# A change to a kernel

A Trainium2 kernel in raw Bass. Each change is traced through the code before it is run; then its result is given, and at the end why.

## The inputs

From the reference program:

~~~python
kernel_name = 'mk_adaln_d1_jaxref_r4_bb4f68'
~~~

The reference program's inputs, by name, type and shape:

~~~text
L0_attn_x: float32 [8, 2048, 256]
L0_attn_Wq: float32 [256, 1024]
L0_attn_Wk: float32 [256, 1024]
L0_attn_Wv: float32 [256, 1024]
L0_attn_Wo: float32 [1024, 256]
L0_attn_Wa: float32 [256, 16]
L0_attn_ba: float32 [16]
L0_ffn_gate_W: float32 [256, 8]
L0_ffn_gate_b: float32 [8]
L0_ffn_expert_W: float32 [8, 256, 256]
L0_ffn_expert_b: float32 [8, 256]
L0_c: float32 [8, 256]
L0_wmod: float32 [256, 1536]
~~~

## The kernel

This version passes the check below. Parts that the changes do not touch are left out, as marked.

~~~python
import concourse.bass as bass
from concourse import mybir
from contextlib import ExitStack
F32 = mybir.dt.float32
F32R = mybir.dt.float32r
ALU = mybir.AluOpType
ACT = mybir.ActivationFunctionType
AX_X = mybir.AxisListType.X
BATCH, SEQ, D = 8, 2048, 256
HEADS, DH = 16, 64
P_DIM = HEADS * DH
EXPERTS = 8
# ... lines 13 to 19 left out
CH = 128
NCH = 4
GT = CH * NCH
NG = BATCH * SEQ // GT
GPB = SEQ // GT
KT = D // 128
PAIRS = HEADS // 2
PT = P_DIM // 128
VW = DH + 1
LO = 32
ROWS = LO + HEADS
ROWS_A = 64
def after(eng, sem, count):
    if isinstance(count, int) and count <= 0:
        return
    eng.wait_ge(sem, count)
def exists(T):
    return not isinstance(T, int) or 0 <= T < NG
def unit(T, u, ahead):
    Tn, p = (T, u + ahead) if u + ahead < PAIRS else (T + 1, u + ahead - PAIRS)
    return Tn, p, Tn * PAIRS + p
# ... lines 41 to 50 left out
    for T in (-1, 0, 1):
# ... lines 52 to 57 left out
    for T in (NG - 2, NG - 1):
# ... lines 59 to 64 left out
    for T in range(GPB):
# ... lines 66 to 69 left out
    for T in range(NG - GPB, NG):
        group(T, T % GPB)
def adaln_block(nc, x, Wq, Wk, Wv, Wo, Wa, ba, gate_W, gate_b, expert_W, expert_b, c, wmod, out):
# ... lines 73 to 76 left out
    with ExitStack() as keep:
        mod = keep.enter_context(nc.sbuf_tensor("mod", [128, 4, KT, BATCH], F32))
        ident = keep.enter_context(nc.sbuf_tensor("ident", [128, 128], F32))
        bank = [keep.enter_context(nc.psum_tensor(f"bank{i}", [128, 512], F32)) for i in range(8)]
        attention_phase(nc, tokens, Wq, Wk, Wv, Wo, Wa, ba, c, wmod, x1_dram, gates_dram, mod, ident, bank)
        expert_phase(nc, x1_dram, gates_dram, gate_W, gate_b, expert_W, expert_b, out_tokens, mod, ident, bank)
def attention_phase(nc, tokens, Wq, Wk, Wv, Wo, Wa, ba, c, wmod, x1_dram, gates_dram, mod, ident, bank):
    with ExitStack() as ctx:
        def sb(name, shape, dt=F32):
            return ctx.enter_context(nc.sbuf_tensor(name, shape, dt))
        def sem(name):
            return ctx.enter_context(nc.semaphore(name))
# ... lines 89 to 91 left out
        wo_hi, wo_lo = (sb("wo_" + h, [128, PT, D], F32R) for h in ("hi", "lo"))
        wa = sb("wa", [128, KT, HEADS])
        ba2 = sb("ba2", [128, HEADS])
        ga = sb("ga", [128, BATCH, D])
        eye4 = sb("eye4", [128, NCH, CH])
        head_sel = sb("head_sel", [ROWS, HEADS, DH], F32R)
        head_sel32 = sb("head_sel32", [ROWS, HEADS])
        zero_row = sb("zero_row", [HEADS, CH])
# ... lines 100 to 104 left out
        x_res = sb("x_res", [128, NCH, D])
        xn = sb("xn", [128, NCH, D])
        stats = sb("stats", [128, NCH, 6])
        mean_var = sb("mean_var", [128, NCH, 2])
        var_eps = sb("var_eps", [128, NCH])
        rstd = sb("rstd", [128, NCH])
        h32 = sb("h32", [128, KT, GT])
        h_hi = [sb(f"h_hi{i}", [128, KT, GT], F32R) for i in range(2)]
        h_lo = [sb(f"h_lo{i}", [128, KT, GT], F32R) for i in range(2)]
        v_sb = sb("v_sb", [128, NCH, HEADS, VW])
        a_tok = sb("a_tok", [128, NCH, HEADS])
# ... lines 116 to 126 stand in the diff
        p_sb = sb("p_sb", [128, 2, 2, GT])
        kd_sb = sb("kd_sb", [128, NCH, 128])
        s_mid = sb("s_mid", [128, 2, NCH - 1, 2 * VW])
        carry = sb("carry", [128, 2, PAIRS, 2 * VW])
        den = sb("den", [128, 2, NCH])
        rden = sb("rden", [128, 2, NCH])
# ... lines 133 to 136 left out
        Q, K, SA, SB, KTR, NUM0, NUM1, DENSE = bank
        S = [SA, SB]
        U = [KTR[:, ch * 2 * VW:(ch + 1) * 2 * VW] for ch in range(NCH - 1)] + [NUM0[:, 0:2 * VW]]
        NUM = [NUM0, NUM1]
        wmod_loaded = sem("wmod_loaded"); small_loaded = sem("small_loaded"); w_loaded = [sem(f"w_loaded{i}") for i in range(5)]
        hi_split = sem("hi_split"); lo_split = sem("lo_split")
        consts_ready = sem("consts_ready"); carry_ready = sem("carry_ready"); ones_ready = sem("ones_ready"); fills = sem("fills")
        silu_e = sem("silu_e"); silu_step = sem("silu_step"); silu_ps = sem("silu_ps"); siluT_ready = sem("siluT_ready")
        mod_ps = sem("mod_ps"); mod_ready = sem("mod_ready"); gates_step = sem("gates_step")
        gates_stored = sem("gates_stored"); ga_loaded = sem("ga_loaded"); ba_ready = sem("ba_ready")
        x_loaded = sem("x_loaded"); res_loaded = sem("res_loaded"); x1_stored = sem("x1_stored")
        ln_step = sem("ln_step"); var_ready = sem("var_ready"); rstd_ready = sem("rstd_ready"); xn_ready = sem("xn_ready")
        hT_ps = sem("hT_ps"); h32_ready = sem("h32_ready"); h_hi_ready = sem("h_hi_ready"); h_lo_ready = sem("h_lo_ready")
        z_ps = sem("z_ps"); zb_ready = sem("zb_ready"); z_exp = sem("z_exp"); a_step = sem("a_step"); a_split = sem("a_split"); a_ready = sem("a_ready")
        arow_ps = sem("arow_ps"); az_ready = sem("az_ready")
        lam_step = sem("lam_step"); lam_hi_ready = sem("lam_hi_ready"); lam_ready = sem("lam_ready")
# ... lines 153 to 160 stand in the diff
        ktr_ps = sem("ktr_ps"); kd_ready = sem("kd_ready")
        u_ps = sem("u_ps"); state_step = sem("state_step"); entry_clamped = sem("entry_clamped")
        num_ps = sem("num_ps"); den_step = sem("den_step"); o_ready = sem("o_ready")
        oT_ps = sem("oT_ps"); oT_hi_ready = sem("oT_hi_ready"); oT_lo_ready = sem("oT_lo_ready")
        def wide(t, dims):
            return t.rearrange(f"p {dims} -> p ({dims})")
# ... lines 167 to 171 left out
        big_w = [(Wq, w_hi["wq"], w_lo["wq"], v_flat[:, 0:W]), (Wv, w_hi["wv"], w_lo["wv"], v_flat[:, W:2 * W]),
                 (Wk, w_hi["wk"], w_lo["wk"], p_flat[:, 0:W]),
                 (Wo[0:P_DIM // 2], wo_hi[:, 0:PT // 2, :], wo_lo[:, 0:PT // 2, :], wide(x_res[:, :, :], "c d")),
# ... lines 175 to 181 left out
        def _(sp):
# ... lines 183 to 186 left out
            for half in range(2):
                sp.dma_start(wmod_half[half], wm[:, :, half * 3 * D:(half + 1) * 3 * D]).then_inc(wmod_loaded, 16)
            sp.dma_start(x_in[:, :, :], tokens[0]).then_inc(x_loaded, 16)
            for n, (src, _, _, raw) in enumerate(big_w):
                if n == WK:
                    sp.wait_ge(mod_ps, 1)
                rows = src.rearrange("(k p) n -> p k n", p=128)
                sp.dma_start(raw.rearrange("p (k n) -> p k n", n=src.shape[1]), rows).then_inc(w_loaded[n], 16)
# ... lines 195 to 198 left out
            def step(T, s, u):
# ... lines 200 to 203 left out
                if u == 0 and exists(T):
                    if isinstance(T, int) and T == 0:
                        sp.wait_ge(lo_split, WO0 + 1)
                    after(sp, x1_stored, T * 16)
                    sp.dma_start(x_res[:, :, :], tokens[bass.ds(T, 1)].rearrange("g p c d -> (g p) c d"))\
                      .then_inc(res_loaded, 16)
# ... lines 210 to 216 left out
        def _(pool):
# ... lines 218 to 230 left out
            pool.affine_select(out=eye4[:, :, :], in_=eye4[:, :, :], compare_op=ALU.not_equal, fill=1.0, base=0,
                               pattern=[[0, NCH], [-1, CH]], channel_multiplier=1).then_inc(consts_ready, 1)
            pool.affine_select(out=head_sel32[:, :], in_=head_sel32[:, :], compare_op=ALU.not_equal, fill=1.0,
                               base=0, pattern=[[-1, HEADS]], channel_multiplier=1).then_inc(fills, 1)
            pool.wait_ge(fills, 6)
            pool.affine_select(out=head_sel32[:, :], in_=head_sel32[:, :], compare_op=ALU.not_equal, fill=1.0,
                               base=-LO, pattern=[[-1, HEADS]], channel_multiplier=1).then_inc(consts_ready, 1)
            pool.wait_ge(mod_ps, 1)
            pool.memset(carry[:, :, :, :], 0.0).then_inc(carry_ready, 1)
            def h_low(T, s, kt):
# ... lines 241 to 261 stand in the diff
                    pool.wait_ge(lo_split, WV + 1)
# ... lines 263 to 269 stand in the diff
            act.wait_ge(small_loaded, 16 * SMALL)
            act.activation(c_e, c_sb, ACT.Exp, scale=-1.0).then_inc(silu_e, 1)
            def split_weight(n):
                _, hi, _, raw = big_w[n]
                act.wait_ge(w_loaded[n], 16)
                act.activation(wide(hi[:, :, :], "k n"), raw, ACT.Copy).then_inc(hi_split, 1)
            def v_out(T, half, ch):
                act.wait_ge(v_ps, T * 8 + half * NCH + ch + 1)
                hs = half * (HEADS // 2)
                act.activation(v_sb[:, ch, hs:hs + HEADS // 2, 0:DH],
                               DENSE[:, :].rearrange("p (h d) -> p h d", d=DH), ACT.Copy).then_inc(v_ready, 1)
            def h_out(T, s, kt):
# ... lines 282 to 290 left out
                act.activation(h_hi[s][:, kt, :], h32[:, kt, :], ACT.Copy).then_inc(h_hi_ready, 1)
            def dense_out(T, s, u, part):
# ... lines 293 to 297 left out
                if job == "a":
                    act.wait_ge(arow_ps, of + 1)
                    after(act, abc_ps, ((of - 1) * PAIRS + PAIRS - 1) * 2)
                    act.activation(az[so][:, :, :].rearrange("r c i -> r (c i)"), DENSE[0:ROWS, :], ACT.Copy)\
                       .then_inc(az_ready, 1)
            def step(T, s, u):
                Tb, _, b = unit(T, u, 1)
                Ta, _, a = unit(T, u, 2)
                if exists(Tb):
                    act.wait_ge(decay_ready, 2 * b + 2)
                    act.wait_ge(ktr_ps, b + 1)
                    for ch in range(NCH):
                        for hd in range(2):
                            ins = act.activation(kd_sb[:, ch, hd * DH:(hd + 1) * DH],
                                                 KTR[:, ch * CH + hd * DH:ch * CH + (hd + 1) * DH], ACT.Copy,
                                                 scale=decay[:, hd, (ch + 1) * CH - 1:(ch + 1) * CH])
                    ins.then_inc(kd_ready, 1)
                if exists(Ta):
# ... lines 316 to 327 stand in the diff
                    act.wait_ge(zb_ready, T + 2)
                    act.activation(a_tok[:, :, :], a_tok[:, :, :], ACT.Exp, scale=-1.0).then_inc(z_exp, 1)
                dense_out(T, s, u, 1)
                if isinstance(T, int) and T == -1:
                    for n in SPLIT_AT.get(u, ()):
                        split_weight(n)
                if exists(T):
                    n = T * PAIRS + u
                    act.wait_ge(oT_ps, n + 1)
# ... lines 337 to 343 stand in the diff
        def _(pe):
            pe.wait_ge(consts_ready, 8)
            pe.wait_ge(silu_step, 3)
            for kt in range(KT):
                mm = pe.transpose(DENSE[:, kt * BATCH:(kt + 1) * BATCH], c_e[:, kt * 128:(kt + 1) * 128],
# ... lines 349 to 373 left out
            def project(Tn, sn, p, w, dst, done):
# ... lines 375 to 378 left out
            def h_job(T, kt):
                after(pe, v_ready, (T - 1) * 8 + 7 + kt)
# ... lines 381 to 423 left out
            def wo_job(T, j):
                if j == 0:
                    after(pe, v_ready, T * 8 + (12 if exists(T + 1) else 8))
                    pe.wait_ge(oT_lo_ready, T * PAIRS + PAIRS)
                    if isinstance(T, int) and T == 0:
                        pe.wait_ge(lo_split, WO1 + 1)
                else:
                    pe.wait_ge(wo_scaled, T * 2 + 1)
# ... lines 432 to 449 left out
            def step(T, s, u):
                n = T * PAIRS + u
                Tb, pb, b = unit(T, u, 1)
                Ta, pa, a = unit(T, u, 2)
                sa = s if u + 2 < PAIRS else 1 - s
                if exists(Tb):
                    pe.wait_ge(q_ready, b + 1)
                    pe.wait_ge(k_ready, b + 1)
                    pe.wait_ge(decay_ready, 2 * b + 2)
                    for ch in range(NCH):
                        tok = slice(ch * CH, (ch + 1) * CH)
                        for hd in range(2):
                            rows = slice(hd * DH, (hd + 1) * DH)
# ... lines 463 to 469 left out
                if exists(Ta):
                    pe.wait_ge(h_lo_ready, Ta * 2 + 2)
                    if isinstance(Ta, int) and a == 0:
                        pe.wait_ge(lo_split, WK + 1)
                    after(pe, qs_ready, a)
                    project(Ta, sa, pa, "wq", Q, q_ps)
                dense_job(T, s, u, 0)
                if exists(Ta):
                    pe.wait_ge(az_ready, Ta + 1)
                    after(pe, p_ready, 2 * a)
                    for hd in range(2):
                        hcol = head_sel[:, 2 * pa + hd, 0:1]
                        pe.matmul(S[hd][:, :], hcol.to_broadcast([ROWS, 128]),
                                  az[sa][:, :, :].rearrange("r c i -> r (c i)"),
                                  start=True, stop=True).then_inc(abc_ps, 1)
                    after(pe, oT_lo_ready, a - 2)
                    project(Ta, sa, pa, "wk", K, k_ps)
                def states(chunks):
                    for ch in chunks:
                        mm = pe.matmul(U[ch], kd_sb[:, ch, :], v_sb[:, ch, 2 * pb:2 * pb + 2, :], start=True, stop=True)
                    mm.then_inc(u_ps, 1)
                if exists(Tb):
                    pe.wait_ge(kd_ready, b + 1)
                    if isinstance(Tb, int) and b == 0:
                        pe.wait_ge(ones_ready, 1)
                    pe.wait_ge(v_ready, Tb * 8 + (NCH if pb < PAIRS // 2 else 2 * NCH))
                    states(range(NCH - 1))
                if exists(T):
# ... lines 498 to 500 left out
                    after(pe, o_ready, 2 * n)
                    for ch in range(NCH):
                        tok = slice(ch * CH, (ch + 1) * CH)
                        state = carry[:, s, u, :] if ch == 0 else s_mid[:, u % 2, ch - 1, :]
                        at = (ch % 2) * 2 * VW
                        num = NUM[ch // 2]
                        pe.matmul(num[:, at:at + 2 * VW], qs_sb[:, u % 2, tok], state, start=True, stop=False)
                        for hd in range(2):
                            mm = pe.matmul(num[:, at + hd * VW:at + (hd + 1) * VW], p_sb[:, u % 2, hd, tok],
                                           v_sb[:, ch, 2 * u + hd, :], start=False, stop=(hd == 1))
                        if ch % 2:
# ... lines 512 to 520 stand in the diff
                    for ch in (2 * half, 2 * half + 1):
                        mm = pe.transpose(K[:, ch * CH:(ch + 1) * CH], o_sb[:, ch, :], ident[:, :])
# ... lines 523 to 529 stand in the diff
                    states(range(NCH - 1, NCH))
                if exists(T):
                    transpose_o(1).then_inc(oT_ps, 1)
            attention_steps(pe, step)
        @block.vector
        def _(dve):
            dve.wait_ge(silu_e, 1)
            dve.tensor_scalar(c_e, c_e, 1.0, None, ALU.add).then_inc(silu_step, 1)
            dve.wait_ge(silu_step, 1)
            dve.reciprocal(c_e, c_e).then_inc(silu_step, 1)
            dve.wait_ge(silu_step, 2)
            dve.tensor_tensor(c_e, c_e, c_sb, ALU.mult).then_inc(silu_step, 1)
            dve.tensor_scalar(ba2[:, :], ba2[:, :], DECAY_BIAS_SHIFT, None, ALU.add).then_inc(ba_ready, 1)
            dve.wait_ge(silu_ps, 1)
            dve.tensor_copy(silu_t[:, :, :], DENSE[:, 0:KT * BATCH].rearrange("p (k b) -> p k b", b=BATCH))\
# ... lines 545 to 551 stand in the diff
            for m in range(MOD_A):
                dve.tensor_scalar(mod[:, m, :, :], mods[:, m, :, :], float(m % 2), None, ALU.add)\
                   .then_inc(mod_ready, 1)
            g_ps = SB[0:BATCH, :].rearrange("b (s d) -> b s d", s=2)
            dve.tensor_scalar(gates_sign, g_ps, 0.0, 2.0, ALU.is_ge, ALU.mult).then_inc(gates_step, 1)
            dve.tensor_scalar(gates, g_ps, -1.0, None, ALU.mult).then_inc(gates_step, 1)
# ... lines 558 to 560 left out
            dve.scalar_tensor_tensor(gates, gates_sign, -1.0, gates, ALU.add, ALU.mult).then_inc(gates_step, 1)
            def split_weight(n):
                _, hi, lo, raw = big_w[n]
                dve.wait_ge(hi_split, n + 1)
                dve.tensor_tensor(wide(lo[:, :, :], "k n"), raw, wide(hi[:, :, :], "k n").bitcast(F32), ALU.subtract)\
                   .then_inc(lo_split, 1)
            def wo_out(T, s, j):
# ... lines 568 to 571 left out
                after(dve, x1_ready, T * 2)
                gb = ga[:, bass.ds(b, 1), :].to_broadcast([128, 2, D])
                dve.tensor_tensor(xn[:, 2 * j:2 * j + 2, :], DENSE[:, :].rearrange("p (c d) -> p c d", d=D), gb,
                                  ALU.mult).then_inc(wo_scaled, 1)
            def ln_stats(T):
                dve.wait_ge(x_loaded, T * 16 + 16)
                for ch in range(NCH):
                    dve.bn_stats(stats[:, ch, :], x_in[:, ch, :]).then_inc(ln_step, 1)
                dve.wait_ge(ln_step, T * 8 + NCH)
                dve.sem_inc(stats_seen)
                for ch in range(NCH):
                    dve.bn_aggr(mean_var[:, ch, :], stats[:, ch, :]).then_inc(ln_step, 1)
                dve.wait_ge(ln_step, T * 8 + 8)
                dve.tensor_scalar(var_eps[:, :].unsqueeze(2), mean_var[:, :, 1:2], LN_EPS, None, ALU.add)\
                   .then_inc(var_ready, 1)
            def ln_apply(T):
                dve.wait_ge(rstd_ready, T + 1)
                after(dve, x1_ready, T * 2 - 2)
# ... lines 590 to 593 left out
            def z_out(T):
                dve.wait_ge(z_ps, T + 1)
                dve.wait_ge(ba_ready, 1)
                dve.tensor_tensor(a_tok[:, :, :], DENSE[:, 0:NCH * HEADS].rearrange("p (c h) -> p c h", h=HEADS),
                                  ba2[:, :].unsqueeze(1).to_broadcast([128, NCH, HEADS]), ALU.add).then_inc(zb_ready, 1)
            def sigmoid(T):
                dve.wait_ge(z_exp, T + 1)
                dve.tensor_scalar(a_tok[:, :, :], a_tok[:, :, :], 1.0, None, ALU.add).then_inc(a_step, 1)
                after(dve, arow_ps, T)
                dve.wait_ge(a_step, T * 3 + 1)
                a, hi, lo = (a_cols[:, :, at:at + HEADS] for at in (ROWS_A, 0, LO))
                dve.reciprocal(a.bitcast(F32), a_tok[:, :, :]).then_inc(a_step, 1)
                dve.wait_ge(a_step, T * 3 + 2)
                dve.tensor_copy(hi, a.bitcast(F32)).then_inc(a_step, 1)
                dve.wait_ge(a_step, T * 3 + 3)
                dve.tensor_tensor(lo, a.bitcast(F32), hi.bitcast(F32), ALU.subtract).then_inc(a_split, 1)
                dve.wait_ge(a_split, T + 1)
                dve.memset(a_cols[0:1, :, 0:ROWS].bitcast(F32), 0.0).then_inc(a_ready, 1)
            def decay_products(T):
                dve.wait_ge(arow_ps, T + 1)
                after(dve, lam_ready, T)
                for ch in range(NCH):
                    tok = slice(ch * CH, (ch + 1) * CH)
                    dve.tensor_tensor_scan(lam_row[:, tok], DENSE[ROWS_A:ROWS_A + HEADS, tok], zero_row[:, :], 1.0,
                                           ALU.mult, ALU.add).then_inc(lam_step, 1)
# ... lines 619 to 626 left out
            def chain(Tb, sb_, pb, b, ch, hd):
                entry = carry[:, sb_, pb, :]
                nb = pb % 2
                if ch == 0 and hd == 0:
                    if sb_ == 0 and not (isinstance(Tb, int) and Tb == 0):
                        i = Tb >> 1
                        dve.wait_ge(state_step, (b - PAIRS + 1) * 8)
                        dve.tensor_scalar(entry, entry, bound[:, bass.ds(i, 1)], neg_bound[:, bass.ds(i, 1)],
                                          ALU.min, ALU.max).then_inc(entry_clamped, 1)
                        dve.wait_ge(entry_clamped, Tb * (PAIRS // 2) - PAIRS + pb + 1)
                    if isinstance(Tb, int) and b == 0:
                        dve.wait_ge(carry_ready, 1)
                    dve.wait_ge(lam_end_ready, b + 1)
                    dve.wait_ge(u_ps, 2 * b + 1)
                if ch == NCH - 1 and hd == 0:
                    dve.wait_ge(u_ps, 2 * b + 2)
                src = entry if ch == 0 else s_mid[:, nb, ch - 1, :]
                dst = s_mid[:, nb, ch, :] if ch < NCH - 1 else carry[:, 1 - sb_, pb, :]
                rows = slice(hd * DH, (hd + 1) * DH)
                cols = slice(hd * VW, (hd + 1) * VW)
                if ch:
                    dve.wait_ge(state_step, b * 8 + ch * 2 + hd - 1)
                dve.scalar_tensor_tensor(dst[rows, cols], src[rows, cols], lam_end[rows, nb, ch:ch + 1], U[ch][rows, cols],
                                         ALU.mult, ALU.add).then_inc(state_step, 1)
            def step(T, s, u):
                n = T * PAIRS + u
                Tb, pb, b = unit(T, u, 1)
                Ta, pa, a = unit(T, u, 2)
                nb = (u + 1) % 2
                na = u % 2
                sb_ = s if u + 1 < PAIRS else 1 - s
                if exists(Tb):
                    for hd in range(2):
                        dve.wait_ge(s_ps, 2 * b + hd + 1)
                        dve.wait_ge(decay_ready, 2 * b + hd + 1)
                        dve.tensor_tensor(p_sb[:, nb, hd, :], S[hd][:, :], decay[:, hd, :], ALU.mult)\
# ... lines 663 to 671 stand in the diff
                if exists(Ta):
                    after(dve, kd_ready, a)
                    for hd in range(2):
# ... lines 675 to 705 stand in the diff
                    dve.wait_ge(lam_ps, a + 1)
                    dve.tensor_copy(lam_end[:, na, :].unsqueeze(2),
                                    Q[:, :].rearrange("p (c i) -> p c i", i=CH)[:, :, CH - 1:CH]).then_inc(lam_end_ready, 1)
                    dve.wait_ge(q_ready, a + 1)
                    if isinstance(Ta, int) and a == 0:
                        dve.wait_ge(lo_split, WO1 + 1)
                    dve.tensor_tensor(qs_sb[:, na, :], Q[:, :], q_sb[:, :], ALU.mult).then_inc(qs_ready, 1)
                dense_out(T, s, u, 1)
                if exists(Tb):
                    for hd in range(2):
                        chain(Tb, sb_, pb, b, NCH - 1, hd)
# ... lines 717 to 719 left out
                if exists(T):
                    dve.wait_ge(oT_hi_ready, n + 1)
                    dve.tensor_tensor(oT_lo[:, u, :], K[:, :], oT_hi[:, u, :].bitcast(F32), ALU.subtract)\
                       .then_inc(oT_lo_ready, 1)
            attention_steps(dve, step)
def expert_phase(nc, x1_dram, gates_dram, gate_W, gate_b, expert_W, expert_b, out_tokens, mod, ident, bank):
    EW = EXPERTS * D
    EB = 512 // D
    BLOCKS = 2 * EXPERTS // EB
    EB_ROWS = 2 * LO + EXPERTS
    BLOCK_ADDS = 2 * EB
    with ExitStack() as ctx:
        def sb(name, shape, dt=F32):
            return ctx.enter_context(nc.sbuf_tensor(name, shape, dt))
        def sem(name):
            return ctx.enter_context(nc.semaphore(name))
        ew_hi, ew_lo = (sb("ew_" + h, [128, KT, EXPERTS, D], F32R) for h in ("hi", "lo"))
# ... lines 737 to 744 left out
        x1 = [sb(f"x1_{i}", [128, NCH, D]) for i in range(GPB)]
        xn = sb("xn2", [128, NCH, D])
        stats = sb("stats2", [128, NCH, 6])
# ... lines 748 to 750 left out
        h32 = sb("h32_2", [128, KT, GT])
        h_hi = [sb(f"h2_hi{i}", [128, KT, GT], F32R) for i in range(2)]
        h_lo = [sb(f"h2_lo{i}", [128, KT, GT], F32R) for i in range(2)]
        sc, p, first, second, tmp = (sb(n, [128, NCH, EXPERTS]) for n in ("sc", "prob", "first", "second", "tmp"))
# ... lines 755 to 757 left out
        combT = sb("combT", [EB_ROWS, GT], F32R)
# ... lines 759 to 761 left out
        loaded = sem("e_loaded"); ew_loaded = [sem(f"ew_loaded{i}") for i in range(EXPERTS // EB)]; gb_loaded = sem("gb_loaded"); hi_split = sem("e_hi_split"); lo_split = sem("e_lo_split")
        fills = sem("e_fills")
        x1_loaded = [sem(f"x1_loaded{i}") for i in range(GPB)]
        out_stored = [sem(f"out_stored{i}") for i in range(GPB)]
        ln_step = sem("ln2_step"); var_ready = sem("var2_ready"); rstd_ready = sem("rstd2_ready"); xn_ready = sem("xn2_ready")
        hT_ps = sem("h2T_ps"); h32_ready = sem("h2_32_ready"); h_hi_ready = sem("h2_hi_ready"); h_lo_ready = sem("h2_lo_ready")
        stats_seen = sem("stats2_seen"); sums_seen = sem("sums_seen")
        gate_ps = sem("gate_ps"); route_step = sem("route_step"); route_exp_in = sem("route_exp_in"); route_exp = sem("route_exp"); total_ready = sem("total_ready")
        comb_ready = sem("comb_ready"); combT_ps = sem("combT_ps"); combT_ready = sem("combT_ready")
        comb_hi = sem("comb_hi"); comb_zero = sem("comb_zero"); comb_split = sem("comb_split")
        bias_ps = sem("bias_ps"); acc_ready = sem("acc_ready"); eb_hi = sem("eb_hi"); eb_ready = sem("eb_ready")
        y_ps = sem("y_ps"); y_added = sem("y_added"); scaled = sem("scaled"); result_ready = sem("result_ready")
        ROUTE = 20
        ROUTE_BLOCK = 3
        ADDS = BLOCKS * BLOCK_ADDS
        def piece(t, q):
            return t[:, :, EB * q:EB * (q + 1), :].rearrange("p k e d -> p k (e d)")
        block = ctx.enter_context(nc.Block())
        @block.sync
        def _(sp):
            def load(T, s):
                after(sp, out_stored[s], (T - s) * (16 // GPB))
                sp.dma_start(x1[s][:, :, :], x1_dram[bass.ds(T, 1)].rearrange("g p c d -> (g p) c d"))\
                  .then_inc(x1_loaded[s], 16)
            load(0, 0)
            sp.wait_ge(fills, 2 + EXPERTS)
            for at in (0, LO, 2 * LO):
                sp.dma_start(eb_raw[at:at + EXPERTS, :], expert_b).then_inc(loaded, 16)
# ... lines 790 to 796 left out
            def store(T, s):
                sp.wait_ge(result_ready, T * 2 + 2)
                sp.dma_start(out_tokens[bass.ds(T, 1)].rearrange("g p c d -> (g p) c d"), x1[s][:, :, :])\
                  .then_inc(out_stored[s], 16)
            def group(T, s):
                if exists(T - 1):
                    store(T - 1, (s - 1) % GPB)
                if exists(T + 3) and not (isinstance(T, int) and T + 3 < 2):
                    load(T + 3, (s + 3) % GPB)
            expert_groups(sp, group)
            store(NG - 1, (NG - 1) % GPB)
            for s in range(GPB):
                sp.wait_ge(out_stored[s], 16 * NG // GPB)
        @block.gpsimd
        def _(pool):
# ... lines 812 to 816 left out
            def result(T, s, pair):
                b = batch_row(T)
                if isinstance(T, int) and T == 0:
                    pool.wait_ge(gb_loaded, 16)
                pool.wait_ge(y_added, T * ADDS + (pair + 1) * (ADDS // 2))
                pool.sem_inc(sums_seen)
                a = acc[s % 2][:, 2 * pair:2 * pair + 2, :]
                rows = x1[s][:, 2 * pair:2 * pair + 2, :]
                pool.tensor_tensor(a, a, gb[:, bass.ds(b, 1), :].to_broadcast([128, 2, D]), ALU.mult).then_inc(scaled, 1)
# ... lines 826 to 836 stand in the diff
        def _(act):
            act.wait_ge(loaded, 16 * 5)
            act.activation(eb[:, :], eb_raw[:, :], ACT.Copy).then_inc(eb_hi, 1)
            def group(T, s):
                if exists(T):
                    for j in range(2):
                        act.wait_ge(bias_ps, T * 2 + j + 1)
                        after(act, result_ready, (T - 2) * 2 + j + 1)
                        act.activation(acc[s % 2][:, 2 * j:2 * j + 2, :], BIAS[j][:, :].rearrange("p (c d) -> p c d", d=D),
                                       ACT.Copy).then_inc(acc_ready, 1)
                if not exists(T + 1):
                    return
                Tn, sn = T + 1, (s + 1) % 2
                b = batch_row(Tn)
                after(act, h_lo_ready, Tn * 2)
                after(act, gate_ps, Tn)
                for kt in range(KT):
                    act.wait_ge(hT_ps, Tn * 2 + kt + 1)
                    act.activation(h32[:, kt, :], HT[:, :], ACT.Identity, bias=mod[:, 2, kt, bass.ds(b, 1)],
                                   scale=mod[:, 3, kt, bass.ds(b, 1)]).then_inc(h32_ready, 1)
                    act.wait_ge(h32_ready, Tn * 2 + kt + 1)
                    act.activation(h_hi[sn][:, kt, :], h32[:, kt, :], ACT.Copy).then_inc(h_hi_ready, 1)
                act.wait_ge(route_exp_in, Tn + 1)
                act.activation(p[:, :, :], sc[:, :, :], ACT.Exp).then_inc(route_exp, 1)
                if isinstance(T, int) and T == -1:
                    for q in range(EXPERTS // EB):
                        act.wait_ge(ew_loaded[q], 16 * EB)
                        act.activation(piece(ew_hi, q), piece(ew_raw, q), ACT.Copy).then_inc(hi_split, 1)
                act.wait_ge(combT_ps, Tn + 1)
                after(act, bias_ps, Tn * 2)
                act.activation(combT[:, :], GATE[0:EB_ROWS, :], ACT.Copy).then_inc(combT_ready, 1)
            expert_groups(act, group)
        @block.tensor
        def _(pe):
# ... lines 871 to 886 left out
            def transpose_h(Tn, kt):
                pe.wait_ge(xn_ready, Tn + 1)
# ... lines 889 to 892 left out
            def gate(Tn):
                pe.wait_ge(h32_ready, Tn * 2 + 2)
# ... lines 895 to 900 left out
            def transpose_comb(Tn):
                pe.wait_ge(comb_split, Tn * 2 + 2)
# ... lines 903 to 905 left out
            def biases(T):
# ... lines 907 to 910 left out
                for j in range(2):
                    for i in range(2):
                        ch = 2 * j + i
                        mm = pe.matmul(BIAS[j][:, i * D:(i + 1) * D], combT[:, ch * CH:(ch + 1) * CH], eb[:, :],
# ... lines 915 to 932 left out
        def _(dve):
            dve.wait_ge(fills, 2 + EXPERTS)
            dve.wait_ge(loaded, 16 * 5)
            lo_rows = slice(2 * LO, EB_ROWS)
# ... lines 937 to 940 left out
            def add(T, s, m):
                j, k = m // BLOCK_ADDS, m % BLOCK_ADDS
# ... lines 943 to 946 left out
                a = acc[s % 2][:, 2 * pair + i, :]
                if e == 0:
                    dve.wait_ge(acc_ready, T * 2 + pair + 1)
                else:
                    dve.wait_ge(y_added, T * ADDS + m - 1)
# ... lines 952 to 961 stand in the diff
                for ch in range(NCH):
                    dve.bn_aggr(mean_var[:, ch, :], stats[:, ch, :]).then_inc(ln_step, 1)
                dve.wait_ge(ln_step, Tn * 8 + 8)
                dve.tensor_scalar(var_eps[:, :].unsqueeze(2), mean_var[:, :, 1:2], LN_EPS, None, ALU.add)\
                   .then_inc(var_ready, 1)
            def ln_apply(Tn, xs):
                dve.wait_ge(rstd_ready, Tn + 1)
                after(dve, hT_ps, Tn * 2)
                for ch in range(NCH):
                    ins = dve.tensor_scalar(xn[:, ch, :], x1[xs][:, ch, :], mean_var[:, ch, 0:1], rstd[:, ch:ch + 1],
                                            ALU.subtract, ALU.mult)
                ins.then_inc(xn_ready, 1)
            def h_low(Tn, sn):
                for kt in range(KT):
                    dve.wait_ge(h_hi_ready, Tn * 2 + kt + 1)
                    dve.tensor_tensor(h_lo[sn][:, kt, :], h32[:, kt, :], h_hi[sn][:, kt, :].bitcast(F32), ALU.subtract)\
                       .then_inc(h_lo_ready, 1)
            def route(Tn, sn, between):
                count = [0]
                def counted(ins):
# ... lines 982 to 984 left out
                    dve.wait_ge(route_step, Tn * ROUTE + count[0])
# ... lines 986 to 988 left out
                s_, p_, f1, f2, t_ = (t[:, :, :] for t in (sc, p, first, second, tmp))
                dve.wait_ge(gate_ps, Tn + 1)
                counted(dve.tensor_tensor(s_, GATE[:, 0:NCH * EXPERTS].rearrange("p (c e) -> p c e", e=EXPERTS),
                                          gbias[:, :].unsqueeze(1).to_broadcast([128, NCH, EXPERTS]), ALU.add))
# ... lines 993 to 995 left out
                dve.wait_ge(route_exp, Tn + 1)
                counted(dve.tensor_reduce(red[:, 1, :], p_, AX_X, ALU.add))
# ... lines 998 to 1004 left out
                counted(dve.scalar_tensor_tensor(t_, f1, -2.0, p_, ALU.mult, ALU.add))
# ... lines 1006 to 1010 left out
                counted(dve.tensor_tensor(f1, f1, f2, ALU.add))
                counted(dve.scalar_tensor_tensor(t_, p_, W_THRES, f1, ALU.max, ALU.mult))
                counted(dve.tensor_reduce(red[:, 7, :], t_, AX_X, ALU.add))
                assert count[0] == ROUTE
                dve.reciprocal(red[:, 0, :], red[:, 7, :]).then_inc(total_ready, 1)
                dve.wait_ge(total_ready, Tn + 1)
                dve.scalar_tensor_tensor(comb[sn][:, :, :], t_, 1.0 / TOP_K, per_expert(red[:, 0, :]), ALU.mult, ALU.mult)\
                   .then_inc(comb_ready, 1)
                cols = [comb_cols[:, :, at:at + EXPERTS] for at in (0, LO, 2 * LO)]
                dve.wait_ge(comb_zero, 1)
                after(dve, combT_ps, Tn)
                dve.wait_ge(comb_ready, Tn + 1)
                dve.tensor_copy(cols[0], comb[sn][:, :, :]).then_inc(comb_hi, 1)
                dve.tensor_copy(cols[2], comb[sn][:, :, :]).then_inc(comb_split, 1)
                dve.wait_ge(comb_hi, Tn + 1)
                dve.tensor_tensor(cols[1], comb[sn][:, :, :], cols[0].bitcast(F32), ALU.subtract).then_inc(comb_split, 1)
            def group(T, s):
                def adds(m0, m1):
                    if exists(T):
                        for m in range(m0, m1):
                            add(T, s, m)
                if exists(T + 1):
                    ln_apply(T + 1, (s + 1) % GPB)
                adds(0, 2 * BLOCK_ADDS)
# ... lines 1035 to 1051 stand in the diff
                        dve.tensor_tensor(piece(ew_lo, q), piece(ew_raw, q), piece(ew_hi, q).bitcast(F32), ALU.subtract)\
                           .then_inc(lo_split, 1)
            expert_groups(dve, group)
_INS = ["L0_attn_x", "L0_attn_Wq", "L0_attn_Wk", "L0_attn_Wv", "L0_attn_Wo", "L0_attn_Wa", "L0_attn_ba",
        "L0_ffn_gate_W", "L0_ffn_gate_b", "L0_ffn_expert_W", "L0_ffn_expert_b", "L0_c", "L0_wmod"]
_OUTS = [((BATCH, SEQ, D), "float32")]
# ... lines 1058 to 1075 left out
~~~

## The check

Each version is built for the chip and then run in the instruction-level simulator with its race detector on. The run must end, and the outputs must be finite and agree with the reference within bounds. A version can fail by a data race, a semaphore race, a deadlock, NaN or inf, wrong values, a read of memory that it has not written, or a refusal by the build. The simulator fills memory that was never written with NaN and refuses most reads of bytes that still belong to an earlier tile.

## Change 1, to the kernel above

~~~diff
--- before.py
+++ after.py
@@ -116,11 +116,12 @@
         a_cols = sb("a_cols", [128, NCH, ROWS_A + HEADS], F32R)
         lam_row = sb("lam_row", [HEADS, GT])
         az = [sb(f"az{i}", [ROWS, NCH, CH], F32R) for i in range(2)]
-        lam = [sb(f"lam{i}", [ROWS, NCH, CH], F32R) for i in range(2)]
+        lam = sb("lam", [ROWS, NCH, CH], F32R)
         oT_hi = sb("oT_hi", [128, PT, GT], F32R)
         oT_lo = sb("oT_lo", [128, PT, GT], F32R)
         q_sb = sb("q_sb", [128, GT])
         k_sb = sb("k_sb", [128, GT])
+        positive = sb("positive", [128, GT])
         qs_sb = sb("qs_sb", [128, 2, GT])
         lam_end = sb("lam_end", [128, 2, NCH])
         decay = sb("decay", [128, 2, GT])
@@ -153,8 +154,8 @@
         v_ps = sem("v_ps"); v_ready = sem("v_ready")
         wo_ps = sem("wo_ps"); wo_scaled = sem("wo_scaled"); x1_ready = sem("x1_ready")
         stats_seen = sem("stats_seen")
-        q_ps = sem("q_ps"); q_exp = sem("q_exp"); q_neg = sem("q_neg"); q_ready = sem("q_ready")
-        k_ps = sem("k_ps"); k_exp = sem("k_exp"); k_neg = sem("k_neg"); k_ready = sem("k_ready")
+        q_ps = sem("q_ps"); q_exp = sem("q_exp"); q_neg = sem("q_neg"); q_pos = sem("q_pos"); q_ready = sem("q_ready")
+        k_ps = sem("k_ps"); k_exp = sem("k_exp"); k_neg = sem("k_neg"); k_pos = sem("k_pos"); k_ready = sem("k_ready")
         abc_ps = sem("abc_ps"); decay_ready = sem("decay_ready")
         lam_ps = sem("lam_ps"); qs_ready = sem("qs_ready"); lam_end_ready = sem("lam_end_ready")
         s_ps = sem("s_ps"); p_ready = sem("p_ready")
@@ -241,21 +242,31 @@
                 pool.wait_ge(h_hi_ready, T * 2 + kt + 1)
                 pool.tensor_tensor(h_lo[s][:, kt, :], h32[:, kt, :], h_hi[s][:, kt, :].bitcast(F32), ALU.subtract)\
                     .then_inc(h_lo_ready, 1)
-            def lam_low(T, s):
+            def lam_low(T):
                 pool.wait_ge(lam_hi_ready, T + 1)
-                hi, lo = (lam[s][at:at + HEADS, :, :].rearrange("r c i -> r (c i)") for at in (0, LO))
+                hi, lo = (lam[at:at + HEADS, :, :].rearrange("r c i -> r (c i)") for at in (0, LO))
                 pool.tensor_tensor(lo, lam_row[:, :], hi.bitcast(F32), ALU.subtract).then_inc(lam_ready, 1)
+            def add_residual(T, j):
+                if j == 0:
+                    pool.wait_ge(res_loaded, (T + 1) * 16)
+                pool.wait_ge(wo_scaled, T * 2 + j + 1)
+                rows = x_res[:, 2 * j:2 * j + 2, :]
+                pool.tensor_tensor(rows, rows, xn[:, 2 * j:2 * j + 2, :], ALU.add).then_inc(x1_ready, 1)
             def step(T, s, u):
+                Ta, _, a = unit(T, u, 2)
+                if exists(Ta):
+                    pool.wait_ge(q_exp, a + 1)
+                    pool.tensor_tensor(q_sb[:, :], positive[:, :], q_sb[:, :], ALU.add).then_inc(q_ready, 1)
                 if u == 0 and exists(T + 1):
                     after(pool, var_ready, T + 2)
                     pool.tensor_tensor(rstd[:, :], var_eps[:, :], half_neg[:, :], ALU.pow).then_inc(rstd_ready, 1)
                 if u == 0 and exists(T - 1):
-                    for j in range(2):
-                        if j == 0:
-                            pool.wait_ge(res_loaded, T * 16)
-                        pool.wait_ge(wo_scaled, (T - 1) * 2 + j + 1)
-                        rows = x_res[:, 2 * j:2 * j + 2, :]
-                        pool.tensor_tensor(rows, rows, xn[:, 2 * j:2 * j + 2, :], ALU.add).then_inc(x1_ready, 1)
+                    add_residual(T - 1, 0)
+                if exists(Ta):
+                    pool.wait_ge(k_exp, a + 1)
+                    pool.tensor_tensor(k_sb[:, :], positive[:, :], k_sb[:, :], ALU.add).then_inc(k_ready, 1)
+                if u == 0 and exists(T - 1):
+                    add_residual(T - 1, 1)
                 if u in (2, 3) and exists(T + 1):
                     h_low(T + 1, 1 - s, u - 2)
                 if isinstance(T, int) and T == -1 and u == 4:
@@ -263,7 +274,10 @@
                     pool.memset(v_sb[:, :, :, DH:VW], 1.0).then_inc(ones_ready, 1)
                     pool.wait_ge(ones_ready, 1)
                 if u == 5 and exists(T + 1):
-                    lam_low(T + 1, 1 - s)
+                    if exists(Ta):
+                        pool.wait_ge(k_ready, a + 1)
+                    lam_low(T + 1)
+                    pool.wait_ge(lam_ready, T + 2)
             attention_steps(pool, step)
         @block.scalar
         def _(act):
@@ -316,12 +330,16 @@
                     act.wait_ge(q_ps, a + 1)
                     after(act, qs_ready, a)
                     act.activation(q_sb[:, :], Q[:, :], ACT.Relu, scale=-1.0).then_inc(q_neg, 1)
+                    after(act, k_ready, a)
+                    act.activation(positive[:, :], Q[:, :], ACT.Relu).then_inc(q_pos, 1)
                     act.wait_ge(q_neg, a + 1)
                     act.activation(q_sb[:, :], q_sb[:, :], ACT.Exp, scale=-1.0).then_inc(q_exp, 1)
                 dense_out(T, s, u, 0)
                 if exists(Ta):
                     act.wait_ge(k_ps, a + 1)
                     act.activation(k_sb[:, :], K[:, :], ACT.Relu, scale=-1.0).then_inc(k_neg, 1)
+                    act.wait_ge(q_ready, a + 1)
+                    act.activation(positive[:, :], K[:, :], ACT.Relu).then_inc(k_pos, 1)
                     act.wait_ge(k_neg, a + 1)
                     act.activation(k_sb[:, :], k_sb[:, :], ACT.Exp, scale=-1.0).then_inc(k_exp, 1)
                 if u == 4 and exists(T + 1):
@@ -337,7 +355,8 @@
                     act.activation(oT_hi[:, u, :], K[:, :], ACT.Copy).then_inc(oT_hi_ready, 1)
                 if u == 5 and exists(T + 1):
                     act.wait_ge(lam_step, (T + 2) * NCH)
-                    act.activation(lam[1 - s][0:HEADS, :, :].rearrange("r c i -> r (c i)"), lam_row[:, :], ACT.Copy)\
+                    after(act, lam_ps, (T + 1) * PAIRS)
+                    act.activation(lam[0:HEADS, :, :].rearrange("r c i -> r (c i)"), lam_row[:, :], ACT.Copy)\
                        .then_inc(lam_hi_ready, 1)
             attention_steps(act, step)
         @block.tensor
@@ -512,9 +531,9 @@
                             mm.then_inc(num_ps, 1)
                 if exists(Ta):
                     pe.wait_ge(lam_ready, Ta + 1)
-                    pe.wait_ge(q_ready, a + 1)
+                    pe.wait_ge(q_pos, a + 1)
                     pe.matmul(Q[:, :], head_sel[:, 2 * pa:2 * pa + 2, :].rearrange("r h d -> r (h d)"),
-                              lam[sa][:, :, :].rearrange("r c i -> r (c i)"), start=True, stop=True).then_inc(lam_ps, 1)
+                              lam[:, :, :].rearrange("r c i -> r (c i)"), start=True, stop=True).then_inc(lam_ps, 1)
                 dense_job(T, s, u, 1)
                 def transpose_o(half):
                     pe.wait_ge(o_ready, 2 * n + half + 1)
@@ -523,7 +542,7 @@
                     return mm
                 if exists(T):
                     if exists(Ta):
-                        pe.wait_ge(k_ready, a + 1)
+                        pe.wait_ge(k_pos, a + 1)
                     transpose_o(0)
                 if exists(Tb):
                     after(pe, o_ready, 2 * b - 1)
@@ -545,7 +564,7 @@
                .then_inc(siluT_ready, 1)
             dve.wait_ge(consts_ready, 8)
             dve.tensor_copy(head_sel[:, :, :], head_sel32[:, :].unsqueeze(2).to_broadcast([ROWS, HEADS, DH]))
-            for t in (*lam, a_cols):
+            for t in (lam, a_cols):
                 dve.memset(t[:, :, :].bitcast(F32), 0.0)
             dve.wait_ge(mod_ps, 1)
             mods = SA[:, 0:MOD_A * KT * BATCH].rearrange("p (m k b) -> p m k b", k=KT, b=BATCH)
@@ -663,9 +682,6 @@
                            .then_inc(p_ready, 1)
                 if u == 2 and exists(T + 1):
                     ln_apply(T + 1)
-                if exists(Ta):
-                    dve.wait_ge(q_exp, a + 1)
-                    dve.scalar_tensor_tensor(q_sb[:, :], Q[:, :], 1.0, q_sb[:, :], ALU.add, ALU.max).then_inc(q_ready, 1)
                 if u == 0 and exists(T + 1):
                     ln_stats(T + 1)
                 dense_out(T, s, u, 0)
@@ -675,31 +691,22 @@
                         dve.wait_ge(abc_ps, 2 * a + hd + 1)
                         dve.tensor_tensor_scan(decay[:, hd, :], S[hd][:, :], eye4[:, :, :].rearrange("p c i -> p (c i)"),
                                                0.0, ALU.mult, ALU.add).then_inc(decay_ready, 1)
-                    dve.wait_ge(k_exp, a + 1)
-                    dve.scalar_tensor_tensor(k_sb[:, :], K[:, :], 1.0, k_sb[:, :], ALU.add, ALU.max).then_inc(k_ready, 1)
                 if exists(T):
                     for half in range(2):
                         dve.wait_ge(num_ps, 2 * n + half + 1)
                         num = NUM[half][:, 0:4 * VW].rearrange("p (e v) -> p e v", v=VW)
                         dve.tensor_scalar(den[:, half, :].unsqueeze(2), num[:, :, DH:VW], DEN_EPS, None, ALU.add)\
                            .then_inc(den_step, 1)
-                        if exists(Tb):
-                            chain(Tb, sb_, pb, b, half, 0)
                         dve.wait_ge(den_step, 4 * n + 2 * half + 1)
                         dve.reciprocal(rden[:, half, :], den[:, half, :]).then_inc(den_step, 1)
-                        if exists(Tb):
-                            chain(Tb, sb_, pb, b, half, 1)
                         dve.wait_ge(den_step, 4 * n + 2 * half + 2)
                         dve.tensor_tensor(o_sb[:, 2 * half:2 * half + 2, :].rearrange("p c (h d) -> p (c h) d", d=DH),
                                           num[:, :, 0:DH], rden[:, half, :].unsqueeze(2).to_broadcast([128, 4, DH]),
                                           ALU.mult).then_inc(o_ready, 1)
-                elif exists(Tb):
-                    for ch in range(2):
+                if exists(Tb):
+                    for ch in range(NCH - 1):
                         for hd in range(2):
                             chain(Tb, sb_, pb, b, ch, hd)
-                if exists(Tb):
-                    for hd in range(2):
-                        chain(Tb, sb_, pb, b, 2, hd)
                 if u == 4 and exists(T + 1):
                     sigmoid(T + 1)
                 if exists(Ta):
@@ -826,11 +833,12 @@
                 pool.wait_ge(scaled, T * 2 + pair + 1)
                 pool.tensor_tensor(rows, rows, a, ALU.add).then_inc(result_ready, 1)
             def group(T, s):
+                if exists(T):
+                    result(T, s, 0)
                 if exists(T + 2):
                     pool.wait_ge(var_ready, T + 3)
                     pool.tensor_tensor(rstd[:, :], var_eps[:, :], half_neg2[:, :], ALU.pow).then_inc(rstd_ready, 1)
                 if exists(T):
-                    result(T, s, 0)
                     result(T, s, 1)
             expert_groups(pool, group)
         @block.scalar
@@ -952,10 +960,11 @@
                 y = Y[2 * (j % 2) + i]
                 dve.scalar_tensor_tensor(a, y[:, (k // 2) * D:(k // 2 + 1) * D], comb[s % 2][:, 2 * pair + i, e:e + 1], a,
                                          ALU.mult, ALU.add).then_inc(y_added, 1)
-            def ln_stats(Tn, xs):
-                dve.wait_ge(x1_loaded[xs], (Tn - xs) * (16 // GPB) + 16)
-                for ch in range(NCH):
-                    dve.bn_stats(stats[:, ch, :], x1[xs][:, ch, :]).then_inc(ln_step, 1)
+            def ln_stats(Tn, xs, ch):
+                if ch == 0:
+                    dve.wait_ge(x1_loaded[xs], (Tn - xs) * (16 // GPB) + 16)
+                dve.bn_stats(stats[:, ch, :], x1[xs][:, ch, :]).then_inc(ln_step, 1)
+            def ln_variance(Tn):
                 after(dve, xn_ready, Tn)
                 dve.wait_ge(ln_step, Tn * 8 + NCH)
                 dve.sem_inc(stats_seen)
@@ -1035,17 +1044,23 @@
                 if exists(T + 1):
                     h_low(T + 1, (s + 1) % 2)
                 adds(2 * BLOCK_ADDS, ROUTE_BLOCK * BLOCK_ADDS)
-                if exists(T + 2):
-                    ln_stats(T + 2, (s + 2) % GPB)
                 first = ROUTE_BLOCK * BLOCK_ADDS
                 def between(k):
                     if exists(T) and k % 2 == 0:
                         add(T, s, first + k // 2 - 1)
+                    if exists(T + 2) and k % 2 and k // 2 < NCH:
+                        ln_stats(T + 2, (s + 2) % GPB, k // 2)
                 if exists(T + 1):
                     route(T + 1, (s + 1) % 2, between)
-                    adds(first + ROUTE // 2, ADDS)
+                    adds(first + ROUTE // 2, ADDS - BLOCK_ADDS)
                 else:
-                    adds(first, ADDS)
+                    adds(first, ADDS - BLOCK_ADDS)
+                    if exists(T + 2):
+                        for ch in range(NCH):
+                            ln_stats(T + 2, (s + 2) % GPB, ch)
+                if exists(T + 2):
+                    ln_variance(T + 2)
+                adds(ADDS - BLOCK_ADDS, ADDS)
                 if isinstance(T, int) and T == -1:
                     for q in range(EXPERTS // EB):
                         dve.wait_ge(hi_split, q + 1)
~~~

### Trace

1. Hunks in order.
- `lam` shrinks from two [48,4,128] F32R tiles to one. `positive` [128,512] F32 is new.
- Semaphores `q_pos` and `k_pos` are new.
- Pool: `lam_low` loses `s`. The residual add is split into `add_residual(T, j)`. Pool now forms `q_sb` and `k_sb` and increments `q_ready` and `k_ready`. It waits on `k_ready` and `lam_ready` around `lam_low`.
- ACT writes `positive` from banks Q and K, and waits for `lam_ps` before rewriting `lam`.
- PE waits `q_pos` before the lam matmul into Q and `k_pos` before `transpose_o(0)` into K.
- DVE: one `lam` memset; both `scalar_tensor_tensor` lines go; chains for ch 0..2 run after the division.
- Expert phase: Pool runs `result(T, s, 0)` before `rstd`. DVE splits `ln_stats` per chunk into `between`, with `ln_variance` before the last 4 adds.

2. Space, legality and formula. Per partition `lam` frees 4·128·4 = 2048 B and `positive` takes 512·4 = 2048 B, so the net is zero. The two Pool adds touch only SBUF (`positive`, `q_sb`, `k_sb`), which matters because the Trainium skill's PSUM page bars GpSimd from PSUM. Old result: max(Q+1, exp(-relu(-Q))). New: relu(Q) + exp(-relu(-Q)). For Q>0 both give Q+1; for Q≤0 both give exp(Q). Same value.

3. Is `positive` complete when Pool reads it? Pool waits only `q_exp >= a+1`, not `q_pos`. ACT issues q_neg, positive (`q_pos`), then Exp (`q_exp`). The Trainium skill's TensorE page calls the ACT queue strict FIFO, though issue order alone is not completion. The kernel itself shows the model: eight `kd_sb` activations carry one increment on the last, and PE reads all eight after `kd_ready`. Engine-attached completion of the later ACTIVATE covers the earlier one in the same way.

4. Reuse of `positive`. The Q write at unit a waits `k_ready >= a`, meaning Pool's k add of a-1 has finished. The K write waits `q_ready >= a+1`, Pool's q add of a. For a=0 the first wait is skipped and nothing has been read. Closed both ways by `after(act, k_ready, a)` and `act.wait_ge(q_ready, a + 1)`.

5. `q_sb` and `k_sb` across units. ACT rewrites `q_sb` after `qs_ready >= a`; DVE increments that after `q_ready >= a`, so Pool's write of a-1 is included. `k_sb` is rewritten after `k_ready >= a`, and ACT has also waited `ktr_ps >= b+1` with b = a-1. PE reads both under `q_ready`/`k_ready >= b+1`.

6. Bank Q. Readers of the projection are now ACT's two Relu lines, the second marked by `q_pos`. PE's lam matmul waits `q_pos >= a+1`; DVE no longer reads Q before `lam_ps`. The next projection waits `qs_ready`. Bank K: `k_pos` follows both Relu reads, and `transpose_o(0)` waits for it. Could the projection for a=1 (T=-1, u=7) overwrite K while ACT reads a=0, since `oT_lo_ready` is skipped at -1? PE opens that step with `k_ready >= 1`, which follows `k_exp`. Closed.

7. Single `lam`. At step T, u=5, Ta=T, p=7, a=8T+7, so the last lam matmul of group T brings `lam_ps` to 8T+8. ACT's wait is `(T + 1) * PAIRS` = 8T+8, exact. At T=-1 it is 0 and is skipped. Pool writes the low rows after `lam_hi_ready`, hence after that wait. PE at u=6 has Ta=T+1 and waits `lam_ready >= T+2`. Rows 16..31 are zeroed once by the DVE memset, and neither writer touches them.

8. Deadlock in attention: Pool now sits inside the q/k loop, so each Pool block must not depend on a later `q_ready` or `k_ready`.
- u=0: q add; `rstd` waits `var_ready >= T+2`; add j=0 waits `wo_scaled >= 2(T-1)+1`; k add; add j=1. DVE reaches `ln_stats` with only S and decay of b, and no longer waits for `q_exp`.
- The table placing dense jobs is left out, but printed waits bound it. `wo_job` j=0 needs `v_ready` at the fourth v job of the next group and all `oT_lo_ready` of its own, so it cannot precede u=0 usefully. The `h_job` waits at v counts 7 and 8 place v7, h0, v8, h1 after it, and `zb_ready` is needed before ACT's part 1 at u=4. With one job per part, wo0, wo1, v5, v6, v7, h0, v8, h1 fill the eight parts of u=0..3.

9. Testing that layout. wo0 at u=0 part 0: PE runs it before `lam_ready`, DVE gives `wo_scaled` in `dense_out(…, 0)`, and Pool goes on to the k add. wo1 at part 1: PE needs `q_pos`; DVE reaches `dense_out(…, 1)` needing `q_ready`, already given first in Pool's step. Neither needs the `k_ready` behind add 0. No cycle.

10. u=2 and u=3: `h_low` waits `h_hi_ready`, produced by ACT's part 1, which follows `q_ready` of that same step; Pool gave it first. `ln_apply` at DVE u=2 waits `x1_ready` from u=0. u=5: `lam_low` waits ACT's end-of-step copy, which needs `lam_step` and `lam_ps` of u=5 and nothing from Pool at u=6. Pool's wait on `k_ready >= a+1` is for its own earlier increment. No cycle.

11. `add_residual(T-1, j)` waits `res_loaded >= ((T-1)+1)*16` = 16T and `wo_scaled >= 2(T-1)+j+1`, the old numbers.

12. DVE chain order. Increments of `state_step` run (0,0),(0,1),(1,0)…(2,1), then ch 3, as before; the wait `b*8 + ch*2 + hd - 1` still names the increment two earlier. U[3] in NUM0 waits `o_ready >= 2b-1`, i.e. half 0 of n=b-1, whose reads precede it. The `den_step` waits remain, so removal of the interleaved chain leaves no unordered read. PE's ch 3 states need `k_pos`, not the later chains.

13. Did the removed DVE waits order anything else? `decay` has `kd_ready`; `qs_sb[:, na]` is rewritten after `num_ps` of n=a-2; `o_sb` is rewritten after `oT_hi_ready` of the previous step. Nothing depended on `k_exp`.

14. Expert adds: ADDS=32, BLOCK_ADDS=4, first=12. Even k=2..20 give m=12..21, then 22..27, variance, 28..31: each once, in order. Odd k=1,3,5,7 give ch 0..3. The call of `between` is left out, but its parity test only makes sense if odd k arrive. At T=-2 the else branch does all four chunks; at T=NG-1 none.

15. Expert waits. `ln_variance` waits `ln_step >= 8Tn+4` and `xn_ready >= Tn`. `var_eps` is rewritten after `rstd_ready >= T+2` was met in `ln_apply(T+1)`. Pool: result 0 needs `y_added >= 32T+16`, then `var_ready >= T+3` after 28 adds, then 32T+32. DVE waits for nothing from those until the next group's `ln_apply`. No cycle.

16. Nothing found fails. The riskiest new access is the shared `positive` buffer, closed by the alternating `k_ready`/`q_ready` waits on ACT; the remaining doubt is the unseen dense table, whose placement the printed waits confine. Forecast: the version passes.

Verdict before the run: it passes the check (chance of passing: 85 in 100).

### Result

The version passed the check.

## Why change 1 passed

A near version failed with a data race:

~~~text
RaceCondition: Serialization hazard (Pool instruction with Q7 core 0 writing SBUF partitions 32-47 then Pool instruction with Q7 core 2 writing SBUF partitions 32-47): the earlier instruction is Pool instruction #25 and engine Pool is only synchronized with Pool instructions through #24 when the current instruction issues; two Q7 cores both reading, or both writing, the same 16 SBUF partitions at the same time can corrupt data and hang the Pool engine (seen on trn2 hardware). Make the Pool engine wait for the earlier instruction's completion before it issues the current one.
Earlier instruction:
[cut]
~~~

From that version to this one (the hunks that bear on the fault; 4 others are left out):

~~~diff
--- before.py
+++ after.py
@@ -275,5 +275,8 @@
                     pool.wait_ge(ones_ready, 1)
                 if u == 5 and exists(T + 1):
+                    if exists(Ta):
+                        pool.wait_ge(k_ready, a + 1)
                     lam_low(T + 1)
+                    pool.wait_ge(lam_ready, T + 2)
             attention_steps(pool, step)
         @block.scalar
~~~

The tightest place is `lam_low` on Pool. Its output is `lam[LO:LO + HEADS]`, partitions 32-47. Q7 cores count from an operand's start partition, so core 0 writes those 16 partitions. The new `q_sb` and `k_sb` adds start at partition 0, so core 2 writes partitions 32-47 there.

The near version lacked `pool.wait_ge(lam_ready, T + 2)` and failed on exactly "core 0 writing SBUF partitions 32-47 then ... core 2". Pool #25 is likely the first `lam_low` (T=-1, u=5). The next is likely the `q_sb` add at u=6, which waits only for `q_exp`, a signal from ACT that says nothing about `lam_low`.

The deciding rule comes from the message: Pool must wait for the earlier instruction's completion. The Trainium skill's GPSIMD page adds that consecutive Pool instructions are no barrier between cores.

The other wait, `pool.wait_ge(k_ready, a + 1)`, guards the opposite order: the `k_sb` add (core 2), then `lam_low` (core 0). At T=-1, u=5 no `Ta` exists, so it is skipped; the v_sb memset before was already waited for by `ones_ready`. That order was not tested on its own: the near version lacked this wait too, but its message names the other order.

The kernel before the change had a `lam_low` on the same partitions, but no q or k add on Pool followed it. Its next Pool work, `rstd` at u=0 (for all but the last group), waits for `var_ready`, which DVE gives after `lam_ps`, which PE gives after `lam_ready`.

The trace in hindsight. The trace reached the pass without the real risk. Step 1 names Pool's two new waits around `lam_low`, step 10 weighs only the `k_ready` one and only for deadlock, and no step compared `lam_low`'s start partition 32 with the start 0 of its neighbours. Step 16 ranked `positive` riskiest; the near version's run points to `lam_low` instead.

The recounts hold: 2048 B each way, `lam_ps` 8T+8, adds 12..21, 22..27 and 28..31, `y_added` 32T+16.

Steps 8 and 9 rested on the left-out dense table ("With one job per part"), and step 14 on the left-out call of `between`. The pass settles that nothing hung in the simulator; it settles nothing about the chip.

To carry over. When elementwise work moves onto Pool beside an instruction whose operand starts at another partition, map each operand's Q7 cores from its own start partition and check that Pool waits for the earlier one's completion, on both sides of it.
